# A change to a kernel

A Trainium2 kernel in raw Bass. Each change is traced through the code before it is run; then its result is given, and at the end why.

## The inputs

The reference program's inputs, by name, type and shape:

~~~text
x: float32 [3125, 128]
src: int32 [50000]
dst: int32 [50000]
edge_type_64: int32 [50000]
edge_weight1: float32 [50000, 1]
L0_gnn_W_in: float32 [128, 64]
L0_gnn_b_in: float32 [64]
L0_gnn_W_out: float32 [64, 128]
L0_gnn_b_out: float32 [128]
L1_gnn_weight: float32 [16, 128, 128]
L1_gnn_w_comp: float32 [64, 16]
L1_gnn_h_bias: float32 [128]
L1_gnn_loop_weight: float32 [128, 128]
~~~

## The kernel

This version passes the check below. Parts that the changes do not touch are left out, as marked.

~~~python
import itertools
from contextlib import ExitStack
import numpy as np
import concourse.bass as bass
from concourse import mybir
F32 = mybir.dt.float32
BF16 = mybir.dt.bfloat16
I32 = mybir.dt.int32
I16 = mybir.dt.int16
U16 = mybir.dt.uint16
ALU = mybir.AluOpType
ACT = mybir.ActivationFunctionType
AX = mybir.AxisListType
ds = bass.ds
P = 128
N = 3125
E = 50000
FEAT = 128
HID = 64
BASES = 16
TYPES = 64
# ... lines 22 to 25 left out
NT = -(-E // P)
TAIL = E - (NT - 1) * P
TC = -(-NT // P)
WIN = 16
WPG = P // WIN
STAGES = WPG // 2
NW = NG * WPG
HI = P // WIN
LO = NPAD // HI
S = NT + NW - 1
U = 10
TURNS = S // U
HALF = S // 2
RING = 4
IOTA_BANK = 7
IDLE_MM = 12
H_FROM = 4
TAIL_H = 22
ROWS = S // 2 + TURNS + NW + 1 + NT
CRING = 6
COEF_BANK = 6
SIXTH, SIXTH_SHIFT = 10923, 16
FREE_SHIFT, FREE_MASK = 12, 0xFF
LAST_SHIFT = 20
ROW = 2
# ... lines 51 to 59 stand in the diff
BANK_BITS = 3
GRING = 64
GSTEP = 4
BATCH = 5
STARTS = (0, 5, 10, 15, 19, 23, NG)
NB = len(STARTS) - 1
# ... lines 66 to 78 stand in the diff
OUT_PARTS = tuple((max(g - 4, 3), g) for g in range(NG, 3, -4)) + ((0, 3),)
# ... lines 80 to 85 stand in the diff
        self.made = 0
    def register(self):
        self.made += 1
        return self.engine.alloc_register(f"{self.name}{self.made}")
    def alu(self, a, b, op):
        out = self.register()
        self.engine.reg_alu(out, a, b, op)
        return out
    def new_word(self):
        self.word, self.left = self.register(), U - 1
        return self.word
    def first(self):
# ... lines 98 to 107 left out
        return self.total, self.engine.snap(self.total, donate=True, min_val=1, max_val=self.top)
    def place(self, total, ring):
        return self.engine.snap(self.alu(total, ring - 1, ALU.bitwise_and), donate=True, min_val=0, max_val=ring - 1)
def tiles_view(flat, c0, c1):
    return flat[c0 * P * P:c1 * P * P].rearrange("(c t e) -> t c e", t=P, e=P)
def build(nc, x, src, dst, etype, norm, W_in, b_in, W_out, b_out, weight, w_comp, h_bias, loop_w, out):
    assert TURNS * U == S
    ctx = ExitStack()
    with ctx:
        def sb(name, shape, dt):
# ... lines 118 to 124 stand in the diff
        h2_dram = nc.dram_tensor("h2_dram", (NPAD, FEAT), F32, kind="Internal").ap()
        CT = sb("CT", [P, NG, NPAD], BF16)
        u0 = sb("u0", [P, NG, PART], BF16)
        ohbuf = sb("ohbuf", [P, U * (P + LO)], BF16)
        acc = sb("acc", [P, NG, HID], F32)
        stage = sb("stage", [P, WPG, LO], BF16)
        keys = sb("keys", [P, 2 * S], F32)
        key2, loP = keys[:, 0:S].bitcast(I16), keys[:, S:2 * S]
        tab_count = sb("tab_count", [1, TURNS, ROW], I32)
        tab_end = sb("tab_end", [1, NW // 2], I32)
        dlP = sb("dlP", [P, S], F32)
        src_col = sb("src_col", [P, NT], I32)
# ... lines 137 to 143 left out
        norm_col = sb("norm_col", [P, NT + 1], F32)
        wc_sb = sb("wc_sb", [P, 2, BASES], F32)
        wc_parts = sb("wc_parts", [P, PARTS, 2, BASES], BF16)
        wc_rest = sb("wc_rest", [P, 2, BASES], F32)
        coef_out = sb("coef_out", [P, HALVES, CCH * BASES], F32)
        tab_sum = sb("tab_sum", [1, TURNS, 2], I32)
        tab_pair = sb("tab_pair", [1, TURNS], I32)
        tab_back = sb("tab_back", [1, NW // 2], I32)
        tab_tile = sb("tab_tile", [1, NT], U16)
        weights = sb("weights", [1, 2, U], F32)
        rings = u0[:, :, :].rearrange("p g k -> p (g k)")
        half = HU * (P + LO)
        halves = [ohbuf[:, 0:half], ohbuf[:, half:2 * half], rings[:, 0:half]]
# ... lines 157 to 163 stand in the diff
        x2b, h2b = between[:, 0:2], between[:, 2:4]
        at = [0]
        def carve_keys(n):
            at[0] += n
            assert at[0] <= 2 * S
            return keys[:, at[0] - n:at[0]]
        fT = carve_keys((BATCH + 1) // 2 * P)
        wout2 = carve_keys(2 * FEAT).rearrange("p (h f) -> p h f", h=2)
        bout = carve_keys(FEAT)
        stats2 = carve_keys(NG * 6).rearrange("p (g k) -> p g k", g=NG)
        mv2 = carve_keys(NG * 2).rearrange("p (g k) -> p g k", g=NG)
        late = CT[:, :, :].rearrange("p g n -> p (g n)").bitcast(F32)
        at = [0]
        def carve(n):
            at[0] += n
            assert at[0] <= late.shape[1]
            return late[:, at[0] - n:at[0]]
# ... lines 181 to 197 left out
        words = carve(TURNS * 2)
# ... lines 199 to 209 left out
        at[0] = TAIL_H * NPAD // 2
# ... lines 211 to 215 left out
        def rows_at(flat):
            ws, ts = flat[:, 0:S // 2].bitcast(I16), flat[:, S // 2:S // 2 + TURNS]
            ends = flat[:, S // 2 + TURNS:S // 2 + TURNS + NW + 1]
            return ws, ts, ends, flat[:, ROWS - NT:ROWS]
        rows = carve(ROWS)
        ws_s, ts_last, end_f, tile_f = rows_at(rows)
        after = CT[:, :, :].rearrange("p g n -> p (g n)").bitcast(F32)
        at2 = [0]
        def carve2(n):
            at2[0] += n
            assert at2[0] <= after.shape[1]
            return after[:, at2[0] - n:at2[0]]
        gring = carve2(GRING * FEAT).rearrange("p (r f) -> p r f", r=GRING)
        coef_flat = carve2(NT * BASES)
        coef = coef_flat.rearrange("p (t b) -> p t b", b=BASES)
        wrel = carve2(BASES * FEAT).rearrange("p (b o) -> p b o", b=BASES)
# ... lines 232 to 238 left out
        kpair = carve2(U * WIN * BASES).rearrange("p (u b d) -> p u b d", u=U, b=BASES)
        zsb = carve2(2 * P * BASES).rearrange("p (h b d) -> p h b d", h=2, b=BASES)
        at[0] = 0
        rows2 = carve_keys(ROWS)
        ws_r, ts_r, ends_r, tile_r = rows_at(rows2)
        bits = carve_keys(TURNS)
        ws_last = carve_keys(TURNS)
# ... lines 246 to 248 left out
        def carve_stage(n):
            at3[0] += n
            assert at3[0] <= stage_f.shape[1]
            return stage_f[:, at3[0] - n:at3[0]]
        ws_f = carve_stage(S)
        turn_i = carve_stage(TURNS + 1).bitcast(I32)
        turn_f = carve_stage(TURNS + 1)
        grp_f = carve_stage(TURNS + 1)
        begun = carve_stage(TURNS + 1)
# ... lines 258 to 283 left out
        cols_made = sem("cols_made")
        sums_read = sem("sums_read")
        counts_made = sem("counts_made")
        pool_t = sem("pool_t")
        parts_made = sem("parts_made")
        rel_tables = sem("rel_tables")
        rows_st = sem("rows_st")
        rows_in = sem("rows_in")
        slots_free = sem("slots_free")
        oh_ready = sem("oh_ready")
# ... lines 294 to 300 stand in the diff
        coef_st = [sem(f"coef_st{b}") for b in range(HALVES)]
        passed = sem("passed")
        deg_done = sem("deg_done")
        deg_cut = sem("deg_cut")
        u_ready = sem("u_ready")
        prop_done = sem("prop_done")
        prop_read = sem("prop_read")
        out_zero = sem("out_zero")
        ld_out = sem("ld_out")
# ... lines 310 to 343 left out
        def _(sp):
            sp.wait_ge(pool_c, 6)
            full = TC - 1
            rest = NT - 1 - full * P
            def load_rows(row, flat, signal):
                sp.dma_start(row[:, 0:full, :], tiles_view(flat, 0, full)).then_inc(signal, 16)
                sp.dma_start(row[0:rest, full, :],
                             flat[full * P * P:(NT - 1) * P].rearrange("(t e) -> t e", e=P)).then_inc(signal, 16)
                sp.dma_start(row[rest:rest + 1, full, 0:TAIL],
                             flat[(NT - 1) * P:E].rearrange("(t e) -> t e", t=1)).then_inc(signal, 16)
# ... lines 354 to 360 left out
            sp.dma_start(bin_sb[:], b_in.unsqueeze(0).broadcast_to([P, HID])).then_inc(ld_par, 16)
# ... lines 362 to 364 left out
            sp.dma_start(tiles_view(types_dram, 0, TC), type_b).then_inc(types_st, 16)
            sp.wait_ge(slots_listed, 1)
            sp.wait_ge(cols_made, 1)
            sp.dma_start(rows_dram, rows[0:1, :]).then_inc(rows_st, 16)
            sp.addr_align(BLOCK, offset=0, max_nops=0)
            def rows_out(first, last):
                with sp.Fori(first, last) as g:
                    for j in range(WPG):
                        if j % 2 == 0:
                            sp.wait_ge(staged, g * STAGES + (j // 2 + 1))
                        sp.dma_start(CT[WIN * j:WIN * (j + 1), ds(g, 1), :].rearrange("d a (h l) -> d (a h) l", h=HI),
                                     stage[:, j, :]).then_inc(ct_in[j // 2], 16)
            rows_out(0, TAIL_H)
            sp.wait_ge(hadded, H_TURNS)
            sp.wait_ge(rows_st, 16)
            rows_out(TAIL_H, NG)
# ... lines 381 to 386 left out
            sp.dma_start(bout, b_out.unsqueeze(0).broadcast_to([P, FEAT])).then_inc(ld_out, 16)
# ... lines 388 to 393 left out
                    sp.dma_start(x2b[:, b % 2, 0:SIZES[b] - 1, :],
                                 x[STARTS[b] * P:(NG - 1) * P].rearrange("(g p) f -> p g f", p=P)).then_inc(x_in[b % 2], 16)
                    sp.dma_start(x2b[0:N - (NG - 1) * P, b % 2, SIZES[b] - 1, :], x[(NG - 1) * P:N]).then_inc(x_in[b % 2], 16)
            load_x(0)
            load_x(1)
            for b in range(NB):
                if b == NB - 2:
                    sp.wait_ge(prop_done, LAYERS * NG)
                    sp.dma_start(wrel[:], weight.rearrange("b i o -> i b o")).then_inc(ld_two, 16)
# ... lines 403 to 409 stand in the diff
                sp.dma_start(batch_rows(x2_dram, b), x2b[:, b % 2, 0:SIZES[b]]).then_inc(x2_st[b % 2], 16)
                sp.wait_ge(h2_made, STARTS[b + 1])
                sp.dma_start(batch_rows(h2_dram, b), h2b[:, b % 2, 0:SIZES[b]]).then_inc(h2_st[b % 2], 16)
                if b + 2 < NB:
                    sp.wait_ge(x2_st[b % 2], 16 * (b // 2 + 1))
                    load_x(b + 2)
            sp.dma_start(coef[:, 0:NT - U, :].rearrange("p t b -> p (t b)"),
                         coef_dram[:, 0:(NT - U) * BASES]).then_inc(ld_coefs, 16)
            for b in range(2):
# ... lines 419 to 423 left out
            sp.addr_align(BLOCK, offset=0, max_nops=0)
            with sp.Fori(0, NT // GRING) as k:
# ... lines 426 to 428 left out
            for i in range(NT % GRING):
                sp.wait_ge(g_in[i], 16 * (NT // GRING + 1))
                sp.sem_inc(gathered, 1)
            for i, (lo, hi) in enumerate(OUT_PARTS):
                sp.wait_ge(out_ready, i + 1)
                whole = min(hi, N // P)
                sp.dma_start(out[lo * P:whole * P].rearrange("(g p) f -> p g f", p=P), h2[:, lo:whole, :]).then_inc(ost, 16)
# ... lines 436 to 439 left out
        def _(pool):
# ... lines 441 to 445 left out
            pool.memset(wc_sb[:], 0.0).then_inc(pool_c, 1)
            pool.iota(iota_i[:], pattern=[[1, S]], base=0, channel_multiplier=0).then_inc(pool_c, 1)
            pool.iota(tidx_i[:], pattern=[[P, TC]], base=0, channel_multiplier=1).then_inc(pool_c, 1)
            pool.memset(ident[:], 0.0).then_inc(pool_c, 1)
            pool.wait_ge(pool_c, 9)
            pool.affine_select(out=ident[:], in_=ident[:], compare_op=ALU.not_equal, fill=1.0, base=0,
                               pattern=[[-1, P]], channel_multiplier=1).then_inc(pool_c, 1)
            pool.memset(ones_bf[:], 1.0).then_inc(pool_c, 1)
            pool.memset(zeros[:], 0.0).then_inc(pool_c, 1)
# ... lines 455 to 485 stand in the diff
                ins.then_inc(pool_t, 1)
                if wait:
                    pool.wait_ge(pool_t, tabled[0])
            turn = lambda row: row[0:1, :].rearrange("p (c u) -> p c u", u=U)
            before = lambda hi: ends_r[0:1, 0:NW].rearrange("p (w k) -> p w k", k=2)[:, :, hi]
            pool.wait_ge(rows_in, 16)
            step_t(pool.iota(turn_i[0:1, :], pattern=[[U, TURNS + 1]], base=-1, channel_multiplier=0), False)
            step_t(pool.memset(grp_f[0:1, :], 0.0), False)
            step_t(pool.tensor_copy(ws_f[0:1, :], ws_r[0:1, :]))
            step_t(pool.tensor_copy(turn_f[0:1, :], turn_i[0:1, :]), False)
            step_t(pool.tensor_copy(ws_last[0:1, :], turn(ws_f)[:, :, U - 1]))
            step_t(pool.tensor_tensor(turn(ws_f), turn(ws_f), weights[:, 1].unsqueeze(1).broadcast_to([1, TURNS, U]), ALU.mult))
# ... lines 498 to 503 left out
            step_t(pool.tensor_scalar(tab_pair[:], bits[0:1, :], -1.0, float(NT + ((1 << U - 1) - 1 << BASE)),
# ... lines 505 to 509 left out
            for g in range(NG):
                step_t(pool.tensor_scalar(begun[0:1, :], turn_f[0:1, :], ends_r[0:1, g * WPG:g * WPG + 1], None, ALU.is_le))
                step_t(pool.tensor_tensor(grp_f[0:1, :], grp_f[0:1, :], begun[0:1, :], ALU.add))
            step_t(pool.tensor_scalar(begun[0:1, :], grp_f[0:1, :], 32.0, None, ALU.mult))
            step_t(pool.tensor_tensor(begun[0:1, 0:TURNS], begun[0:1, 0:TURNS], grp_f[0:1, 1:TURNS + 1], ALU.add))
            step_t(pool.tensor_copy(tab_sum[:, :, 1], begun[0:1, 0:TURNS]), False)
# ... lines 516 to 520 left out
            for b in range(NB):
                pool.wait_ge(x_in[b % 2], 16 * (b // 2 + 1) + (16 if b == NB - 1 else 0))
                rows = x2b[:, b % 2, 0:SIZES[b]]
                pool.tensor_tensor(rows, rows, bout.unsqueeze(1).broadcast_to([P, SIZES[b], FEAT]),
# ... lines 525 to 527 left out
            pool.wait_ge(cols_made, 2)
            place = pool.alloc_register("tile_place")
            def gather(j):
                tile = NT - 1 - j
# ... lines 532 to 536 left out
            for first in range(GRING, NT, GSTEP):
                last = min(first + GSTEP, NT) - 1
                freed = NT - 1 - (last - GRING)
                pool.load(place, tab_tile[0:1, freed:freed + 1])
                pool.wait_ge(pair_in, pool.snap(place, min_val=1, max_val=2 * S))
                pool.sem_inc(passed, 1)
                for j in range(first, last + 1):
                    gather(j)
        @block.vector
        def _(dve):
# ... lines 547 to 593 left out
            halves_of = lambda row: row[0:1, :].rearrange("p (n k) -> p n k", k=HU)
# ... lines 595 to 597 left out
            step(dve.scalar_tensor_tensor(bank_s[0:1, :], sixth_i[0:1, :], float(-CRING), ws_s[0:1, :], ALU.mult, ALU.add))
            step(dve.tensor_tensor(turn(banked), turn(bank_s), weights[:, 0].unsqueeze(1).broadcast_to([1, TURNS, U]),
                                   ALU.mult))
            step(dve.tensor_reduce(words[0:1, :], halves_of(banked), AX.X, ALU.add))
            step(dve.scalar_tensor_tensor(words[0:1, :], halves_of(ws_s)[:, :, HU - 1], float(1 << FREE_SHIFT), words[0:1, :],
                                          ALU.mult, ALU.add))
            step(dve.tensor_single_scalar(tab_count[:, :, 0:2], words[0:1, :].rearrange("p (c i) -> p c i", i=2),
                                          float(CRING << FREE_SHIFT), ALU.add), False)
# ... lines 606 to 609 left out
            twice = lambda rows: rows.unsqueeze(2).broadcast_to([P, HALF, 2])
# ... lines 611 to 621 left out
            def split_parts():
                dve.wait_ge(ld_par, 64)
                step(dve.tensor_copy(wc_parts[:, 0], wc_sb[:]))
                step(dve.tensor_tensor(wc_rest[:], wc_sb[:], wc_parts[:, 0], ALU.subtract))
                step(dve.tensor_copy(wc_parts[:, 1], wc_rest[:]))
                step(dve.tensor_tensor(wc_parts[:, 2], wc_rest[:], wc_parts[:, 1], ALU.subtract))
                dve.sem_inc(parts_made, 1)
            def make_means():
                dve.wait_ge(stats_made, 1)
                step(dve.tensor_single_scalar(less_mean, row_sums, -1.0 / FEAT, ALU.mult))
                dve.sem_inc(norm_made, 1)
            def make_scales():
                dve.wait_ge(stats_made, 2)
                step(dve.tensor_scalar(squares, squares, 1.0 / FEAT, EPS, ALU.mult, ALU.add))
                dve.sem_inc(norm_made, 1)
                dve.wait_ge(act_c, 1)
# ... lines 638 to 656 stand in the diff
                    col = slice(s, s + 1) if isinstance(s, int) else ds(s, 1)
                    if u % HU == 0:
                        if not isinstance(s, int) or s >= HALVES * HU:
                            dve.wait_ge(pairs_done, c * U + (u - (HALVES - 1) * HU))
                        cols = slice(s, s + HU) if isinstance(s, int) else ds(s, HU)
                        dve.tensor_tensor(ohA[h][:].rearrange("p u (k e) -> p u k e", e=2),
                                          iota16[:, 0:P].rearrange("p (k e) -> p k e", e=2).unsqueeze(1)
                                          .broadcast_to([P, HU, P // 2, 2]),
# ... lines 665 to 677 stand in the diff
                dve.tensor_copy(hT[:, 0:n * P], ps[:, 7, 0:n * P]).then_inc(hcopied, 1)
            def add_bias(q):
                n = min(4, NG - 4 * q)
                dve.wait_ge(hmul, q + 1)
# ... lines 682 to 717 stand in the diff
            dve.sem_inc(deg_cut, 1)
            step(dve.tensor_scalar(small[:, 3, :], deg, 0.0, None, ALU.is_gt), False)
            dve.wait_ge(act_c, 2 + NG)
            step(dve.reciprocal(small[:, 4, :], small[:, 4, :]))
            step(dve.tensor_tensor(dis[:], small[:, 4, :], small[:, 3, :], ALU.mult))
            def scaled(k, b):
                return v_tmp[:, k, 0:SIZES[b]], dis[:, STARTS[b]:STARTS[b + 1]].unsqueeze(2).broadcast_to([P, SIZES[b], HID])
            def thirds(u, b):
                rows = u[:, STARTS[b]:STARTS[b + 1], :].rearrange("p g (k h) -> p g k h", k=3)
# ... lines 727 to 736 left out
            def between_blocks(b):
# ... lines 738 to 747 left out
                gs = slice(STARTS[b], STARTS[b + 1])
# ... lines 749 to 781 left out
            pairs = Turn(dve, "pair", NT)
            def operands(c, first=False, nodes=ps[:, IOTA_BANK, 0:WIN], between=None):
                row = slice(TURNS - 1 - c, TURNS - c) if isinstance(c, int) else ds(c * -1 + (TURNS - 1), 1)
                dve.load(pairs.new_word(), tab_pair[0:1, row])
                counts = [pairs.first()]
                for u in range(U):
                    if u % 2 == 0:
# ... lines 789 to 792 left out
                        if not first:
                            dve.wait_ge(pairs2, c * U + (u + 2 - U))
                    total, tiles = counts[u]
                    back = U - 1 - u
                    dve.tensor_copy(gpair[:, u:u + 1, :], gring[:, ds(pairs.place(total, GRING), 1), :]).then_inc(pair_in, 1)
                    dl = dlP[:, back:S - U + back + 1]
                    dl = dl[:, S - U - c * U:S - U - c * U + 1] if isinstance(c, int) else dl[:, ds(c * -U + (S - U), 1)]
                    dve.scalar_tensor_tensor(kpair[:, u, :, :], nodes.unsqueeze(1).broadcast_to([P, BASES, WIN]), dl,
                                             coef_flat[:, ds(tiles * -BASES + NT * BASES, BASES)].unsqueeze(2)
                                             .broadcast_to([P, BASES, WIN]),
                                             ALU.is_equal, ALU.mult).then_inc(pair_in, 1)
                    if between is not None and u % 2 == 1:
                        between(u // 2)
            operands(0, first=True)
            dve.wait_ge(ld_coefs, 16)
            dve.addr_align(BLOCK, offset=0, max_nops=0)
            with dve.Fori(1, TURNS - 1) as c:
                operands(c)
            def add_x2(i):
                lo, hi = OUT_PARTS[i]
                dve.wait_ge(turned_back, i + 1)
                dve.tensor_tensor(h2[:, lo:hi, :], x2[:, lo:hi, :],
                                  ps[:, 6 + i % 2, 0:(hi - lo) * P].rearrange("p (g f) -> p g f", f=P),
                                  ALU.add).then_inc(out_ready, 1)
            dve.wait_ge(x2_in, 16)
            operands(TURNS - 1, nodes=iota16[:, 0:WIN], between=add_x2)
            for i in range(HU, len(OUT_PARTS)):
                add_x2(i)
        @block.tensor
        def _(pe):
# ... lines 823 to 828 left out
            for c in range(TC):
                last = pe.matmul(ps[:, 2, 0:NW], ones_bf[:], endM[:, c, :], start=(c == 0), stop=(c == TC - 1))
            last.then_inc(pe_setup, 1)
            for c in range(TC):
                n = min(P, NT - c * P)
                last = pe.matmul(ps[0:1, 5, c * P:c * P + n], af[:, c:c + 1], ident[:, 0:n], start=True, stop=True)
            last.then_inc(turned, 1)
            pe.wait_ge(src_made, 1)
            for c in range(TC):
                n = min(P, NT - c * P)
                last = pe.matmul(ps[:, 6, c * P:c * P + n], src_f[:, c, :], ident[:, 0:n], start=True, stop=True)
            last.then_inc(turned, 1)
            def pick(bank, parts):
                for h in range(2):
                    for k in parts:
                        for c in range(TC):
                            last = pe.matmul(ps[:, bank + h, 0:HALF], fields[:, k, c, :], onT[:, c, h * HALF:(h + 1) * HALF],
                                             start=(k == parts[0] and c == 0), stop=(k == parts[-1] and c == TC - 1))
                last.then_inc(pe_setup, 1)
# ... lines 848 to 852 left out
            pe.wait_ge(cols_made, 1)
            pick(4, (3, 4))
            pe.wait_ge(ld_norm, 16 * 3)
            for c in range(TC):
                n = min(P, NT + 1 - c * P)
                last = pe.matmul(ps[:, 7, c * P:c * P + n], norm_f[:, c, :], ident[:, 0:n], start=True, stop=True)
            last.then_inc(turned, 1)
            zb, zw = zeros[:, 0:P // 2].bitcast(BF16), zeros[:, 0:256].bitcast(BF16)
            for r in range(CRING):
                if r % 4 == 0:
                    pe.wait_ge(sums_read, r // 4 + 1)
                pe.matmul(ps[:, r, :], zb, zw, start=True, stop=True).then_inc(slots_free, 1 if r < CRING - 1 else CRING)
            pe.wait_ge(counts_made, 1)
            def turn_x(q):
                n = min(4, NG - 4 * q)
                pe.wait_ge(act_c, 1 + 4 * q + n)
                if q == 0:
                    pe.wait_ge(cols_made, 3)
                else:
                    pe.wait_ge(hadded, q)
                for i in range(n):
                    last = pe.transpose(ps[:, 7, i * P:(i + 1) * P], x_sb[:, 4 * q + i, :], ident[:])
                last.then_inc(htrans, 1)
            def times_w_in(q):
# ... lines 877 to 880 left out
                for i in range(n):
                    last = pe.matmul(ps[:, 7, i * HID:(i + 1) * HID], hT[:, i * P:(i + 1) * P],
                                     win_sb[:], start=True, stop=True)
                last.then_inc(hmul, 1)
            numbers = itertools.count()
            def fresh(name):
                return pe.alloc_register(f"{name}{next(numbers)}")
            def bank_of(word, place):
                bits = fresh("bank")
                if place == HU - 1:
                    pe.reg_alu(bits, word, LAST_SHIFT, ALU.logical_shift_right)
                    return psf[:, ds(pe.snap(bits, donate=True, min_val=0, max_val=CRING - 1) * 512, LO)]
                top = CRING - 1 << BANK_BITS * place
                pe.reg_alu(bits, word, (1 << BANK_BITS) - 1 << BANK_BITS * place, ALU.bitwise_and)
# ... lines 895 to 908 stand in the diff
                    if u % HU == 0:
                        pe.wait_ge(oh_ready, c * (U + 2) + (u // HU + 1) * (HU + 1))
                        free = fresh("free")
                        pe.reg_alu(high_bits, word, FREE_SHIFT, ALU.logical_shift_right)
                        pe.reg_alu(free, high_bits, FREE_MASK, ALU.bitwise_and)
# ... lines 914 to 937 stand in the diff
                        times_w_in(q)
# ... lines 939 to 948 stand in the diff
                for m in range(NG):
                    last = pe.matmul(ps[:, 7, m:m + 1], CT[:, k, m * P:(m + 1) * P], ones_bf[:, 0:1],
                                     start=False, stop=True, skip_group_check=True)
# ... lines 952 to 960 stand in the diff
                    add_degrees(k)
                added = ready
# ... lines 963 to 969 stand in the diff
                pe.wait_ge(acc_done, b + 1)
                if b:
                    pe.wait_ge(x2_added, b)
                for i in range(0, SIZES[b], 2):
                    n = min(2, SIZES[b] - i)
                    rows = acc[:, STARTS[b] + i:STARTS[b] + i + n, :].rearrange("p g h -> p (g h)")
                    last = pe.transpose(ps[0:n * HID, 6, i // 2 * P:(i // 2 + 1) * P], rows, ident[:])
                last.then_inc(acc_turned, 1)
            def times_w_out(b):
                pe.wait_ge(acc_copied, b + 1)
                for k in range(SIZES[b] // 2):
                    last = pe.matmul(ps[:, 7, k * 2 * P:(k + 1) * 2 * P], fT[:, k * P:(k + 1) * P],
                                     wout2[:].rearrange("p h f -> p (h f)"), start=True, stop=True)
                if SIZES[b] % 2:
                    last = pe.matmul(ps[:, 6, 3 * P:4 * P], fT[0:HID, 2 * P:3 * P], wout2[0:HID, 0, :],
                                     start=True, stop=True)
                last.then_inc(out_mm, 1)
            for layer in range(LAYERS):
                u = u0 if layer % 2 == 0 else u1
                for b in range(NB):
# ... lines 990 to 992 left out
                    def sums(i, lo, hi, onto_zeros=False, b=b, got=got):
                        m = STARTS[b] + i
                        at = (got % 2) * 1536 + i * SLOT
                        for k in range(lo, hi):
                            ins = pe.matmul(psf[:, at:at + PART], CT[:, k, m * P:(m + 1) * P], u[:, k, :],
# ... lines 998 to 1007 left out
                    elif layer == 0 and b == 1:
                        pass
                    elif b == 0:
# ... lines 1011 to 1031 left out
            for b in range(H_TURNS):
                if b >= 2:
                    pe.wait_ge(h2_copied, b - 1)
                for i in range(min(4, NG - 4 * b)):
                    last = pe.transpose(ps[:, RING + b % 2, i * P:(i + 1) * P], h2[:, 4 * b + i, :], ident[:])
                last.then_inc(h2_turned, 1)
            pe.wait_ge(h2_copied, H_TURNS)
            pe.wait_ge(ld_two, 48)
            def group_output(g):
                half = g % 2
                pe.wait_ge(zcopied, g * WPG + WPG)
                pe.wait_ge(routed, g + 1)
                bank = ps[:, ds(half + RING, 1), 0:P].rearrange("p a n -> p (a n)")
                for b in range(BASES):
                    rows = zsb[:, ds(half, 1), b, :].rearrange("p a d -> p (a d)")
                    pe.matmul(bank, wrel[:, b, :], rows, start=(b == 0), stop=False)
                pe.matmul(bank, loopw[:], h2T[:, ds(g * -P + (NG - 1) * P, P)], start=False, stop=True).then_inc(zgrp, 1)
# ... lines 1049 to 1052 left out
            def sum_pairs(c, between=None):
                n = TURNS - 1 - c if isinstance(c, int) else c * -1 + (TURNS - 1)
                pe.load([summed.new_word(), groups_reg], tab_sum[0:1, slice(n, n + 1) if isinstance(c, int) else ds(n, 1), :]
                        .rearrange("p c k -> p (c k)"))
                counts = [summed.first()]
                for u in range(U):
# ... lines 1059 to 1064 left out
                    pe.matmul(ps[:, ds(summed.place(counts[u][0], RING), 1), 0:WIN * BASES], gpair[:, u, :],
                              kpair[:, u, :, :].rearrange("p b d -> p (b d)"), start=False, stop=True,
                              skip_group_check=True).then_inc(pairs2, 1)
                    if between is not None and u % 2 == 1:
                        between(u // 2)
            def complete_groups():
# ... lines 1071 to 1074 left out
                with pe.If(done < now):
                    with pe.Fori(done, now) as g:
# ... lines 1077 to 1079 left out
            def turn_back(i):
                lo, hi = OUT_PARTS[i]
                pe.wait_ge(routed, 2 + NG - lo)
                if i >= 2:
                    pe.wait_ge(out_ready, i - 1)
                for g in range(lo, hi):
                    last = pe.transpose(ps[:, 6 + i % 2, (g - lo) * P:(g - lo + 1) * P],
                                        relu_out[:, g * P:(g + 1) * P], ident[:])
                last.then_inc(turned_back, 1)
            pe.addr_align(BLOCK, offset=0, max_nops=0)
            with pe.Fori(0, TURNS - 1) as c:
                sum_pairs(c)
                complete_groups()
            assert OUT_PARTS[-2][0] * WPG >= U
            turn_back(0)
            turn_back(1)
            assert len(OUT_PARTS) == HU + 2
            sum_pairs(TURNS - 1, between=lambda pair: turn_back(pair + 1) if pair else None)
            pe.reg_alu(done_reg, groups_reg, 31, ALU.bitwise_and)
            with pe.Fori(pe.snap(done_reg, min_val=0, max_val=NG - 1), NG) as g:
# ... lines 1100 to 1102 left out
        def _(act):
# ... lines 1104 to 1111 left out
            act.copy(tile_f[0:1, :], ps[0:1, 5, 0:NT]).then_inc(cols_made, 1)
# ... lines 1113 to 1115 left out
            act.copy(src_col[:], ps[:, 6, 0:NT]).then_inc(cols_made, 1)
            act.wait_ge(ld_x, 32)
            for g in range(NG):
                last = act.activation(passed_on[:, g, :], x_sb[:, g, :], ACT.Copy, accum_out=row_sums[:, g:g + 1])
            last.then_inc(stats_made, 1)
            act.wait_ge(turned, 3)
            act.copy(norm_col[:], ps[:, 7, 0:NT + 1]).then_inc(cols_made, 1)
            act.wait_ge(norm_made, 1)
            for g in range(NG):
                last = act.activation(passed_on[:, g, :], x_sb[:, g, :], ACT.Square, bias=less_mean[:, g:g + 1],
                                      accum_out=squares[:, g:g + 1])
            last.then_inc(stats_made, 1)
# ... lines 1128 to 1134 left out
            wreg = [act.alloc_register(f"end{i}") for i in range(WPG // 2)]
# ... lines 1136 to 1140 left out
            def copy_windows(g, phase, first=False):
                act.load(last_ends, tab_end[0:1, slice(0, STAGES) if first else ds(g * STAGES, STAGES)])
                for i in range(STAGES):
                    act.reg_alu(pair_end, last_ends[i], MASK, ALU.bitwise_and)
                    act.wait_ge(pairs_done, act.snap(pair_end, min_val=1, max_val=S))
                    if not first:
                        act.wait_ge(ct_in[i], g * 32)
                    bank = (phase * WPG + 2 * i) % CRING
                    act.copy(stage[:, 2 * i:2 * i + 2, :], ps[:, bank:bank + 2, 0:LO]).then_inc(staged, 1)
                    act.wait_ge(staged, g * STAGES + (i + 1))
                    act.copy(ps[:, bank:bank + 2, 0:LO], zeros[:].unsqueeze(1).broadcast_to([P, 2, LO])).then_inc(slots_free, 2)
            copy_windows(0, 0, first=True)
            act.addr_align(BLOCK, offset=0, max_nops=0)
            assert (NG - 1) % 3 == 0 and 3 * WPG % CRING == 0
            with act.Fori(0, (NG - 1) // 3) as q:
# ... lines 1156 to 1169 left out
            def make_h2(b):
                act.wait_ge(x2_made, b + 1)
                gs = slice(STARTS[b], STARTS[b + 1])
# ... lines 1173 to 1186 left out
            for b in range(H_TURNS):
# ... lines 1188 to 1191 left out
            def copy_sums(k, half):
                n = WPG // 2
                first = (NG - 1 - k) * n if isinstance(k, int) else k * -n + (NG - 1) * n
                act.load(wreg, tab_back[0:1, slice(first, first + n) if isinstance(k, int) else ds(first, n)])
                for i in range(WPG):
                    j = WPG - 1 - i
                    bank = -j % RING
                    act.wait_ge(pairs2, window_end(j))
                    act.copy(zsb[:, half, :, j * WIN:(j + 1) * WIN],
                             ps[:, bank, 0:WIN * BASES].rearrange("p (b d) -> p b d", b=BASES)).then_inc(zcopied, 1)
                    act.wait_ge(zcopied, k * WPG + (i + 1))
                    act.copy(ps[:, bank, 0:WIN * BASES], zeros[:, 0:WIN * BASES]).then_inc(slots2, 1)
            def route(k, half):
                act.wait_ge(zgrp, k + 1)
                at = slice((NG - 1 - k) * P, (NG - k) * P) if isinstance(k, int) else ds(k * -P + (NG - 1) * P, P)
                act.activation(relu_out[:, at], ps[:, RING + half, 0:P], ACT.Relu, bias=hb[:, 0:1]).then_inc(routed, 1)
            copy_sums(0, 0)
            copy_sums(1, 1)
            act.addr_align(BLOCK, offset=0, max_nops=0)
            with act.Fori(1, NG // 2) as q:
                for half in range(2):
                    route(q * 2 + (half - 2), half)
                    copy_sums(q * 2 + half, half)
# ... lines 1215 to 1224 left out
def norm_scales(dve, step, mv, small, lo, hi):
    step(dve.reciprocal(small[:, 0, lo:hi], small[:, 0, lo:hi]))
    step(dve.scalar_tensor_tensor(small[:, 1, lo:hi], mv[:, lo:hi, 0], -1.0, small[:, 0, lo:hi], ALU.mult, ALU.mult))
_ORDER = ("x", "src", "dst", "edge_type_64", "edge_weight1", "L0_gnn_W_in", "L0_gnn_b_in", "L0_gnn_W_out",
          "L0_gnn_b_out", "L1_gnn_weight", "L1_gnn_w_comp", "L1_gnn_h_bias", "L1_gnn_loop_weight")
def kernel(**inputs):
# ... lines 1231 to 1234 left out
    for name in _ORDER:
# ... lines 1236 to 1239 left out
        args.append(nc.dram_tensor(name, a.shape, mybir.dt.from_np(a.dtype), kind="ExternalInput").ap())
    out = nc.dram_tensor("out", (N, FEAT), F32, kind="ExternalOutput").ap()
    build(nc, *args, out)
    return run_bass_kernel_spmd(nc, [arrays], core_ids=[0]).results[0]["out"]
~~~

## The check

Each version is built for the chip and then run in the instruction-level simulator with its race detector on. The run must end, and the outputs must be finite and agree with the reference within bounds. A version can fail by a data race, a semaphore race, a deadlock, NaN or inf, wrong values, a read of memory that it has not written, or a refusal by the build. The simulator fills memory that was never written with NaN and refuses most reads of bytes that still belong to an earlier tile. The race detector takes semaphore waits and drains, with what follows from them, as order. Queue order serves between TensorE's matmuls and transposes, except in the row-tile case below; on another engine it does not order a compute instruction's write after an earlier compute instruction's read, whatever the distance. It also counts as data races, when nothing orders them, two engines on one PSUM bank and 32-partition quadrant, reads included; two matmuls from different row tiles of one tiling mode into one bank and quadrant; and two Pool instructions in which different Q7 cores both read or both write the same 16 partitions, the cores being counted from each operand's start partition. A wait on an engine's compute instruction covers its earlier compute instructions. Most reads of SBUF or PSUM bytes last written under another tensor's name are refused, padding included.

## Change 1, to the kernel above

~~~diff
--- before.py
+++ after.py
@@ -51,9 +51,8 @@
 FAR = 4095
 FIELDS = 5
 CCH = 8
-COEF_MM = 6
-COEF_TYPES, COEF_OUT = 4, 9
 CHALF = CCH * P // 2
+CBUFS, CLAG = 4, 2
 PARTS = 3
 HALVES = 3
 HU = U // 2
@@ -66,13 +65,17 @@
 SIZES = tuple(hi - lo for lo, hi in zip(STARTS, STARTS[1:]))
 assert all(n % 2 == 0 or n == BATCH for n in SIZES)
 PC0 = 12
-CT_TURNS = -(-NT // CCH)
+CHUNKS = -(-NT // CCH)
 DEG_FROM = NT // U + 2
 H_TURNS = -(-NG // 4)
 PART = 3 * HID
 BASE = 10
 MASK = (1 << BASE) - 1
 BLOCK = 256
+COEF_AT = (2, 7)
+COEF_TURNS = -(-CHUNKS // len(COEF_AT))
+COEF_FROM = TURNS - 1 - COEF_TURNS
+assert CHUNKS + CLAG <= (COEF_TURNS + 1) * len(COEF_AT)
 assert max(S, NW, NT) <= MASK and NW % RING == 0 and RING == 4
 assert all(w * SIXTH >> SIXTH_SHIFT == w // CRING for w in range(NW)) and CRING <= 1 << BANK_BITS
 assert NW + CRING <= FREE_MASK
@@ -80,6 +83,10 @@
 SLOT = 256
 DIV, DIV_SHIFT = 5243, 21
 assert N * DIV < 1 << 24 and all(n * DIV >> DIV_SHIFT == n // LO for n in range(N))
+def chunk_at(c, u):
+    if c < COEF_FROM or u not in COEF_AT:
+        return None
+    return (c - COEF_FROM) * len(COEF_AT) + COEF_AT.index(u)
 class Turn:
     def __init__(self, engine, name, top):
         self.engine, self.name, self.top = engine, name, top
@@ -118,7 +125,7 @@
             return ctx.enter_context(nc.sbuf_tensor(name, shape, dt))
         def sem(name):
             return ctx.enter_context(nc.semaphore(name))
-        coef_dram = nc.dram_tensor("coef_dram", (P, CT_TURNS * CCH * BASES), F32, kind="Internal").ap()
+        coef_dram = nc.dram_tensor("coef_dram", (P, CHUNKS * CCH * BASES), F32, kind="Internal").ap()
         types_dram = nc.dram_tensor("types_dram", (TC * P * P,), BF16, kind="Internal").ap()
         rows_dram = nc.dram_tensor("rows_dram", (1, ROWS), F32, kind="Internal").ap()
         x2_dram = nc.dram_tensor("x2_dram", (NPAD, FEAT), F32, kind="Internal").ap()
@@ -157,7 +164,7 @@
         ohA = [h[:, 0:HU * P].rearrange("p (u k) -> p u k", u=HU) for h in halves]
         ohB = [h[:, HU * P:].rearrange("p (u k) -> p u k", u=HU) for h in halves]
         u1 = ohbuf[:, 0:NG * PART].rearrange("p (g k) -> p g k", g=NG)
-        cbuf = rings[:, half:half + HALVES * CHALF].rearrange("p (b e) -> p b e", b=HALVES)
+        cbuf = rings[:, half:half + CBUFS * CHALF].rearrange("p (b e) -> p b e", b=CBUFS)
         ps = ctx.enter_context(nc.psum_tensor("ps", [P, 8, 512], F32))
         psf = ps[:, :, :].rearrange("p b n -> p (b n)")
         between = ohbuf[:, 0:4 * 2 * BATCH * P].bitcast(F32).rearrange("p (k g f) -> p k g f", k=4, g=BATCH)
@@ -294,7 +301,7 @@
         pairs_done = sem("pairs_done")
         staged = sem("staged")
         ct_in = [sem(f"ct_in{r}") for r in range(STAGES)]
-        et_in = [sem(f"et_in{b}") for b in range(HALVES)]
+        et_in = [sem(f"et_in{b}") for b in range(CBUFS)]
         typed = sem("typed")
         coef_mm = sem("coef_mm")
         coef_cp = sem("coef_cp")
@@ -403,7 +410,7 @@
                     sp.dma_start(loopw[:], loop_w).then_inc(ld_two, 16)
                     sp.dma_start(hb[:], h_bias.unsqueeze(1)).then_inc(ld_two, 16)
                     for b3 in range(HALVES):
-                        sp.wait_ge(coef_st[b3], 16 * ((CT_TURNS + 2 - b3) // HALVES))
+                        sp.wait_ge(coef_st[b3], 16 * ((CHUNKS + 2 - b3) // HALVES))
                     sp.dma_start(coef[:, NT - U:NT, :].rearrange("p t b -> p (t b)"),
                                  coef_dram[:, (NT - U) * BASES:NT * BASES]).then_inc(ld_coef, 16)
                 sp.wait_ge(x2_made, b + 1)
@@ -455,31 +462,25 @@
             for u in range(U):
                 pool.memset(weights[:, 0, u:u + 1], float(1 << (BANK_BITS * (u % HU) if u % HU < HU - 1 else LAST_SHIFT))).then_inc(pool_c, 1)
                 pool.memset(weights[:, 1, u:u + 1], float(1 << BASE + U - 2) if u == U - 1 else -float(1 << BASE + max(u - 1, 0))).then_inc(pool_c, 1)
-            def load_types(c, b):
+            def load_types(c):
                 lo = c * (CCH * P)
-                span = slice(lo, lo + CCH * P) if isinstance(c, int) else ds(lo, CCH * P)
-                pool.dma_start(cbuf[:, b, :], types_dram[span].rearrange("(h e) -> h e", h=2).unsqueeze(0)
-                               .broadcast_to([TYPES, 2, CHALF])).then_inc(et_in[b], 16)
-            def reload_types(c, b):
-                pool.wait_ge(coef_mm, c - (HALVES - 1))
-                load_types(c, b)
-            def store_coefs(c, b):
+                pool.dma_start(cbuf[:, c % CBUFS, :], types_dram[lo:lo + CCH * P].rearrange("(h e) -> h e", h=2).unsqueeze(0)
+                               .broadcast_to([TYPES, 2, CHALF])).then_inc(et_in[c % CBUFS], 16)
+            def reload_types(c):
+                pool.wait_ge(coef_mm, c - (CBUFS - 1))
+                load_types(c)
+            def store_coefs(c):
                 pool.wait_ge(coef_cp, c + 1)
                 at = c * (CCH * BASES)
-                span = slice(at, at + CCH * BASES) if isinstance(c, int) else ds(at, CCH * BASES)
-                pool.dma_start(coef_dram[:, span], coef_out[:, b]).then_inc(coef_st[b], 16)
+                pool.dma_start(coef_dram[:, at:at + CCH * BASES], coef_out[:, c % HALVES]).then_inc(coef_st[c % HALVES], 16)
             pool.wait_ge(types_st, 16)
-            for c in range(HALVES):
-                load_types(c, c)
-            reload_types(HALVES, 0)
-            assert (CT_TURNS - 1 - HALVES) % HALVES == 0
-            pool.addr_align(BLOCK, offset=0, max_nops=0)
-            with pool.Fori(0, (CT_TURNS - 1 - HALVES) // HALVES) as q:
-                for j in range(HALVES):
-                    reload_types(q * HALVES + (j + 1 + HALVES), (j + 1) % HALVES)
-                    store_coefs(q * HALVES + j, j)
-            for c in range(CT_TURNS - HALVES, CT_TURNS + 1):
-                store_coefs(c - 1, (c - 1) % HALVES)
+            for c in range(CBUFS):
+                load_types(c)
+            for c in range(CHUNKS + CLAG):
+                if c >= CLAG:
+                    store_coefs(c - CLAG)
+                if c + CBUFS < CHUNKS:
+                    reload_types(c + CBUFS)
             tabled = [0]
             def step_t(ins, wait=True):
                 tabled[0] += 1
@@ -638,19 +639,20 @@
                 step(dve.reciprocal(small[:, 0, :], small[:, 0, :]))
                 step(dve.tensor_tensor(small[:, 1, :], less_mean, small[:, 0, :], ALU.mult))
                 dve.sem_inc(norm_made, 1)
-            def type_rows(c, b, loaded):
-                dve.wait_ge(et_in[b], loaded)
+            def type_rows(c):
+                b = c % CBUFS
+                dve.wait_ge(et_in[b], 16 * (c // CBUFS + 1))
                 dve.tensor_scalar(cbuf[:, b, :], cbuf[:, b, :], typ[:, 0:1], None, ALU.is_equal).then_inc(typed, 1)
-            def finish_coefs(c, b, stored):
+            def finish_coefs(c):
+                b, at = c % HALVES, c % CLAG * CCH * BASES
                 dve.wait_ge(coef_mm, c + 1)
-                if stored is not None:
-                    dve.wait_ge(coef_st[b], stored)
-                tiles = slice(c * CCH, (c + 1) * CCH) if isinstance(c, int) else ds(c * CCH, CCH)
+                if c >= HALVES:
+                    dve.wait_ge(coef_st[b], 16 * (c // HALVES))
                 dve.tensor_tensor(coef_out[:, b].rearrange("p (h i b) -> p i h b", h=2, b=BASES),
-                                  ps[:, COEF_BANK, 0:CCH * BASES].rearrange("p (i h b) -> p i h b", h=2, b=BASES),
-                                  norm_col[:, tiles].rearrange("p (h i) -> p i h", h=2).unsqueeze(3)
+                                  ps[:, COEF_BANK, at:at + CCH * BASES].rearrange("p (i h b) -> p i h b", h=2, b=BASES),
+                                  norm_col[:, c * CCH:(c + 1) * CCH].rearrange("p (h i) -> p i h", h=2).unsqueeze(3)
                                   .broadcast_to([P, CCH // 2, 2, BASES]), ALU.mult).then_inc(coef_cp, 1)
-            def onehots(c, phase, loaded=None, stored=None, coefs=True):
+            def onehots(c, phase):
                 for u in range(U):
                     h = (2 * phase + u // HU) % HALVES
                     s = c * U + u
@@ -665,13 +667,12 @@
                                           key2.rearrange("p (s e) -> p s e", e=2)[:, cols, :].unsqueeze(2)
                                           .broadcast_to([P, HU, P // 2, 2]), ALU.is_equal).then_inc(oh_ready, 1)
                     dve.tensor_scalar(ohB[h][:, u % HU, :], iota16[:], loP[:, col], None, ALU.is_equal).then_inc(oh_ready, 1)
-                    if u == COEF_TYPES and loaded is not None:
-                        type_rows(c, phase, loaded)
-                    if u == COEF_OUT and coefs:
-                        finish_coefs(c - 1, (phase - 1) % HALVES, stored)
-            onehots(0, 0, 16, coefs=False)
-            split_parts()
-            dve.wait_ge(cols_made, 3)
+                    n = chunk_at(c, u) if isinstance(c, int) else None
+                    if n is not None and n < CHUNKS:
+                        type_rows(n)
+                    if n is not None and CLAG <= n < CHUNKS + CLAG:
+                        finish_coefs(n - CLAG)
+            onehots(0, 0)
             def copy_turned(q):
                 n = min(4, NG - 4 * q)
                 dve.wait_ge(htrans, q + 1)
@@ -682,36 +683,29 @@
                 dve.tensor_tensor(acc[:, 4 * q:4 * q + n, :],
                                   ps[:, 7, 0:n * HID].rearrange("p (g h) -> p g h", h=HID),
                                   bin_sb[:, :].unsqueeze(1).broadcast_to([P, n, HID]), ALU.add).then_inc(hadded, 1)
-            for c in range(1, HALVES + 1):
-                onehots(c, c % HALVES, 16 * (c // HALVES + 1), 16 if c > HALVES else None)
+            for c in range(1, H_FROM + 1):
+                if c == H_FROM:
+                    make_scales()
+                onehots(c, c % HALVES)
                 if c == 1:
                     make_means()
-            make_scales()
-            onehots(HALVES + 1, 1, 32, 16)
-            first = HALVES + 2
-            peeled = -(-(H_FROM + 2 * H_TURNS + 1 - first) // HALVES)
-            assert H_FROM >= HALVES + 1 and (H_FROM + 2 * H_TURNS + 1) * U <= (TAIL_H + 1) * WPG + CRING
-            for c in range(first, first + peeled * HALVES):
-                onehots(c, c % HALVES, 16 * (c // HALVES + 1), 16 * ((c - 1) // HALVES))
+            first = H_FROM + 2 * H_TURNS + 1
+            assert (H_FROM + 2 * H_TURNS + 1) * U <= (TAIL_H + 1) * WPG + CRING
+            for c in range(H_FROM + 1, first):
+                onehots(c, c % HALVES)
                 q, odd = divmod(c - H_FROM, 2)
                 if odd and 0 <= q < H_TURNS:
                     copy_turned(q)
                 if not odd and 0 < q <= H_TURNS:
                     add_bias(q - 1)
+            split_parts()
             dve.addr_align(BLOCK, offset=0, max_nops=0)
-            assert (CT_TURNS - first) % HALVES == 2
-            with dve.Fori(peeled, (CT_TURNS - first) // HALVES) as q:
+            looped = (COEF_FROM - first) // HALVES
+            with dve.Fori(0, looped) as q:
                 for j in range(HALVES):
-                    phase = (first + j) % HALVES
-                    onehots(q * HALVES + (first + j), phase, q * 16 + 16 * ((first + j) // HALVES + 1),
-                            q * 16 + 16 * ((first + j - 1) // HALVES))
-            for c in range(CT_TURNS - 2, CT_TURNS + 1):
-                onehots(c, c % HALVES, 16 * (c // HALVES + 1) if c < CT_TURNS else None, 16 * ((c - 1) // HALVES))
-            dve.addr_align(BLOCK, offset=0, max_nops=0)
-            assert (TURNS - CT_TURNS - 1) % HALVES == 0
-            with dve.Fori(0, (TURNS - CT_TURNS - 1) // HALVES) as q:
-                for j in range(HALVES):
-                    onehots(q * HALVES + (CT_TURNS + 1 + j), (CT_TURNS + 1 + j) % HALVES, coefs=False)
+                    onehots(q * HALVES + (first + j), (first + j) % HALVES)
+            for c in range(first + looped * HALVES, TURNS):
+                onehots(c, c % HALVES)
             dve.wait_ge(deg_done, 1)
             deg = ps[:, 7, 0:NG]
             step(dve.tensor_scalar(small[:, 2, :], deg, 1.0, None, ALU.max))
@@ -895,14 +889,12 @@
                 return psf[:, ds(pe.snap(bits, donate=True, min_val=0, max_val=top) * (512 >> BANK_BITS * place), LO)]
             count_words = [pe.alloc_register(f"count_word{i}") for i in range(4)]
             high_bits = pe.alloc_register("high_bits")
-            def count_pairs(c, phase, coefs=True, pair=None):
-                if pair is None:
-                    pe.load(count_words[0:2], tab_count[0:1, slice(c, c + 1) if isinstance(c, int) else ds(c, 1), :]
+            def count_pairs(c, phase, odd):
+                if not odd:
+                    n = min(2, TURNS - c) if isinstance(c, int) else 2
+                    pe.load(count_words[0:2 * n], tab_count[0:1, slice(c, c + n) if isinstance(c, int) else ds(c, n), :]
                             .rearrange("p c i -> p (c i)"))
-                elif not pair:
-                    n = min(2, TURNS - c)
-                    pe.load(count_words[0:2 * n], tab_count[0:1, c:c + n, :].rearrange("p c i -> p (c i)"))
-                words = count_words[2:4] if pair else count_words[0:2]
+                words = count_words[2:4] if odd else count_words[0:2]
                 for u in range(U):
                     h = (2 * phase + u // HU) % HALVES
                     word = words[u // HU]
@@ -914,24 +906,27 @@
                         pe.wait_ge(slots_free, pe.snap(free, donate=True, min_val=1, max_val=FREE_MASK))
                     pe.matmul(bank_of(word, u % HU), ohA[h][:, u % HU, :], ohB[h][:, u % HU, :], start=False,
                               stop=True, skip_group_check=True).then_inc(pairs_done, 1)
-                    if coefs and u == COEF_MM:
-                        if isinstance(c, int) and c == 0:
+                    m = chunk_at(c, u) if isinstance(c, int) else None
+                    if m is not None and m < CHUNKS:
+                        if m == 0:
                             pe.wait_ge(parts_made, 1)
-                            pe.wait_ge(cols_made, 2)
-                        else:
-                            pe.wait_ge(coef_cp, c)
-                        pe.wait_ge(typed, c + 1)
+                            pe.wait_ge(cols_made, 3)
+                        if m >= CLAG:
+                            pe.wait_ge(coef_cp, m - CLAG + 1)
+                        pe.wait_ge(typed, m + 1)
+                        at = m % CLAG * CCH * BASES
                         for i in range(CCH // 2):
                             n = 2 * BASES
                             for k in range(PARTS):
-                                last = pe.matmul(ps[:, COEF_BANK, i * n:(i + 1) * n], cbuf[:, phase, i * P:(i + 1) * P],
+                                last = pe.matmul(ps[:, COEF_BANK, at + i * n:at + (i + 1) * n],
+                                                 cbuf[:, m % CBUFS, i * P:(i + 1) * P],
                                                  wc_parts[:, k].rearrange("p h b -> p (h b)"), start=(k == 0),
                                                  stop=(k == PARTS - 1))
                         last.then_inc(coef_mm, 1)
-            assert (CT_TURNS - 1) % HALVES == 0
-            peeled = -(-(H_FROM + 2 * H_TURNS) // HALVES)
-            for c in range(1 + peeled * HALVES):
-                count_pairs(c, c % HALVES)
+            peeled = H_FROM + 2 * H_TURNS
+            assert peeled % 2 == 0
+            for c in range(peeled):
+                count_pairs(c, c % HALVES, c % 2)
                 q, odd = divmod(c - H_FROM, 2)
                 if 0 <= q < H_TURNS:
                     if odd:
@@ -939,10 +934,11 @@
                     else:
                         turn_x(q)
             pe.addr_align(BLOCK, offset=0, max_nops=0)
-            looped = (DEG_FROM - 1) // HALVES
-            with pe.Fori(peeled, looped) as q:
-                for j in range(1, HALVES + 1):
-                    count_pairs(q * HALVES + j, j % HALVES)
+            period = 2 * HALVES
+            looped = (min(COEF_FROM, DEG_FROM) - peeled) // period
+            with pe.Fori(0, looped) as q:
+                for j in range(period):
+                    count_pairs(q * period + (peeled + j), (peeled + j) % HALVES, j % 2)
             def add_degrees(k):
                 for r in range(STAGES):
                     pe.wait_ge(ct_in[r], 32 * (k + 1))
@@ -952,9 +948,8 @@
                 return last
             pe.matmul(ps[:, 7, :], zb, zw, start=True, stop=True)
             added = 0
-            assert looped * HALVES % 2 == 1
-            for c in range(1 + looped * HALVES, TURNS):
-                count_pairs(c, c % HALVES, coefs=c < CT_TURNS, pair=c % 2)
+            for c in range(peeled + looped * period, TURNS):
+                count_pairs(c, c % HALVES, c % 2)
                 ready = max(c - DEG_FROM + 1, 0) * (NG - 2) // (TURNS - DEG_FROM)
                 assert ready * WPG <= max(c * U - NT, 0)
                 for k in range(added, ready):
@@ -963,7 +958,7 @@
             for k in range(added, NG):
                 last = add_degrees(k)
             last.then_inc(deg_done, 1)
-            pe.wait_ge(coef_cp, CT_TURNS)
+            pe.wait_ge(coef_cp, CHUNKS)
             for _ in range(IDLE_MM):
                 pe.matmul(ps[:, COEF_BANK, :], zb, zw, start=True, stop=True)
             def turn_acc(b):
~~~

### Trace

1. Diff hunks in order.
- Constants: `COEF_MM`, `COEF_TYPES` and `COEF_OUT` go. `CBUFS, CLAG = 4, 2`, `COEF_AT = (2, 7)` and `COEF_FROM` come, and `CT_TURNS` becomes `CHUNKS`.
- `chunk_at(c, u)` maps a place in the turns to a chunk number.
- `coef_dram` has the same shape. `cbuf` goes from 3 to 4 slots in `u0`, and `et_in` from 3 to 4 semaphores. SP's `coef_st` totals are respelled.
- Pool: loads, reloads and stores are unrolled (`et_in`, `coef_mm`, `coef_cp`, `coef_st`).
- DVE: `type_rows` and `finish_coefs` take a chunk number, and `finish_coefs` reads at a column offset in bank 6. `split_parts` moves, `wait_ge(cols_made, 3)` is removed, and the loops are recut.
- PE: `count_pairs` always pairs its word loads. Coefficient matmuls go to `at = m % CLAG * CCH * BASES` in bank 6 and wait one chunk further back. The loops are recut, so bank 7 is zeroed earlier.

2. Numbers. NT = 391, NW = 200, S = 590, TURNS = 59 and CHUNKS = 49. COEF_TURNS = 25 and COEF_FROM = 33. The new assert reads 51 <= 52. Chunk places run from n = 0 at (turn 33, u 2) through n = 48 at (57, 2) to n = 51 at (58, 7). The last finish is chunk 48 at n = 50, place (58, 2).

3. Does the fourth `cbuf` slot fit? `half` = 5 * 528 = 2640, plus 4 * 512 gives 4688. `rings` holds 25 * 192 = 4800. It fits, and both are under the name `u0`. The layer's later writes of `u0` follow `deg_done`, which PE raises after chunk 48's matmuls at turn 57.

4. Slot reuse. `reload_types(c + 4)` waits `coef_mm >= c + 1`, which means chunk c, in the same slot, has been consumed. DVE's `et_in` wait for chunk 0 is 16, for chunk 4 it is 32, and for chunk 48 (slot 0) it is 208 = 13 loads. Only one load per semaphore is in flight, because the reload follows the matmul, which follows `typed`, which follows the earlier `et_in` wait. No mixed counts occur.

5. `coef_out`. `finish_coefs(c)` waits `coef_st[c % 3] >= 16 * (c // 3)`. For c = 3 that is 16, the store of chunk 0. SP's totals are 17, 16 and 16 stores, which matches 49 chunks dealt over three semaphores.

6. Is `norm_col` still ordered with the removed DVE wait? ACT's copy raises `cols_made` to 3. PE waits `pe.wait_ge(cols_made, 3)` at m = 0, and DVE waits `coef_mm` before reading. The chain holds.

7. Loops. DVE: `first` = 19, `looped` = 4 covers turns 19 to 30, and Python covers 31 to 58. PE: `peeled` = 18, `looped` = (33 - 18) // 6 = 2 covers 18 to 29, and Python covers 30 to 58. No chunk place falls inside a `Fori`, and an odd turn always follows its even turn's load. At c = 58, `n = min(2, 1)` loads two words.

8. Bank 7 is zeroed after turn 29 on PE. DVE's last `add_bias(6)` comes after `onehots(18)`, and PE has waited on `oh_ready` for later turns, which covers it. This closes.

9. Could the waits deadlock? DVE at place n waits for chunk n - 2's matmuls, one turn back. PE at place m waits `coef_cp >= m - 1`, which is the finish DVE does at its own place m. PE never needs a later DVE place, and Pool's reload of chunk m + 1 needs only `coef_mm >= m - 2`. `parts_made` comes after turn 18, well before turn 33. No cycle appears.

10. Bank 6. Chunk m's columns start at 0 for even m and at 128 for odd m, 128 fp32 columns each. Both halves lie in the single 512-column bank `COEF_BANK`. Different columns are therefore used, but bank and quadrants are shared. By the Trainium skill's PSUM page, a TensorE write and a VectorE read on one bank and quadrant collide even at disjoint columns, and the hardware does not arbitrate.

11. Question: is chunk m's matmul ordered against `finish_coefs(m - 1)`? Take m = 1, at PE place (33, 7).
- PE waits before it: `coef_cp` is not waited at all, since m < CLAG. `typed >= 2` is raised at DVE (33, 7). `oh_ready >= 33 * 12 + 12` covers DVE only through turn 33.
- `finish_coefs(0)` runs at n = 2, DVE place (34, 2), later than all of these. So PE does not wait for the read.
- In the other direction, `finish_coefs(0)` waits `coef_mm >= 1`, which is chunk 0 only. DVE's latest `pairs_done` wait is at u = 0 of turn 34: 340 + 0 - 10 = 330. Chunk 1's matmuls follow pair 337 (count 338), so that wait does not cover them.
- `type_rows(2)`, just before it, waits `et_in[2] >= 16`, an initial load that waits on no chunk.
Nothing orders the two.

12. Middle trip, m = 20 at place (43, 2). PE waits `coef_cp >= 19`, which covers chunks 0 to 18, then `typed >= 21`. `finish_coefs(19)` is at DVE (43, 7). It waits `coef_mm >= 20` (chunks 0 to 19), and the last `pairs_done` wait is 430 - 5 = 425, while chunk 20 follows pair 432. Its `coef_st[1] >= 96` is the store of chunk 16. Pool issued that store after `coef_mm >= 18` at most. `type_rows(21)` waits the load issued after `coef_mm >= 18`. Still unordered, so DVE reads columns 128 to 255 of bank 6 while PE may write columns 0 to 127.

13. Last trip, m = 48 at (57, 2). `finish_coefs(47)` at (57, 7) waits `coef_mm >= 48`, and chunk 48 raises 49. The pair is open again. `finish_coefs(48)` itself is ordered, and the idle matmuls follow `coef_cp >= 49`. The removed version waited `coef_cp >= c` before chunk c, which kept the bank exclusive. The lag of two gives that up.

14. Remaining: DVE `tensor_tensor` takes one PSUM operand and writes SBUF, and each matmul writes 32 columns inside one bank. Each `start=True` clears written-bits over the bank, but each group of three is consecutive and finished groups keep their data. Values stay right where no collision occurs.

15. Weighing. Buffers, counts, shapes and deadlock close. The open fault is PE writing bank 6 for chunk m against DVE reading bank 6 for chunk m - 1, in all four quadrants, with no semaphore path either way, for every m from 1 to 48. The check counts that as a data race. The forecast is a PSUM bank race, met around turns 33 and 34.

Verdict before the run: it fails with a data race (chance of passing: 5 in 100).

### Result

The version failed with a data race.

~~~text
PsumBankConflict: PSUM bank conflict (core 0): PE WRITE(ps) and the earlier DVE READ(ps) both use PSUM bank 6, partitions 0-31, and nothing orders them: the earlier instruction is DVE instruction #486 and engine PE is only synchronized with DVE instructions through #480.
Prior Instruction I-3197 : DVE TensorTensor wait:S[coef_mm]>=1 out=[dt.float32@coef_out_set:[[384, 128], [16, 4], [64, 2], [1, 16]]] in=[dt.float32@ps_set+3072:[[4096, 128], [1, 128]], dt.float32@norm_col_set:[[392, 128], [1, 4], [4, 2], [0, 16]]] op=AluOpType.mult  update:S[coef_cp]++1
Current Instruction I-7701 :  PE Matmult wait:S[typed]>=2 out=[dt.float32@ps_set+3200:[[4096, 128], [1, 32]]] in=[dt.bfloat16@wc_parts_set:[[96, 128], [1, 32]], dt.bfloat16@u0_set+3152:[[4800, 128], [1, 128]]] start_tensor_calc=True stop_tensor_calc=False tile_size=(128, 128) tile_position=(0, 0) 
~~~

## Trying a fix

Step 11 found it: I-3197 is `finish_coefs(0)`, waiting `coef_mm` >= 1, and I-7701 is chunk 1's first matmul, waiting `typed` >= 2, at bank 6 byte offset 3200. DVE #486 lies beyond #480. One bank admits one chunk, so the lag `CLAG` must be 1.

~~~diff
--- before.py
+++ after.py
@@ -53,5 +53,5 @@
 CCH = 8
 CHALF = CCH * P // 2
-CBUFS, CLAG = 4, 2
+CBUFS, CLAG = 4, 1
 PARTS = 3
 HALVES = 3
~~~

Before chunk m, PE now waits `coef_cp >= m`, and `finish_coefs(m - 1)` moves to place m, needing only PE's place m - 1. That orders every read before the next write without a cycle. All column offsets become 0. The assert reads 50 <= 52; the last finish falls at (57, 7), and Pool still makes 49 stores. The late placement and four `cbuf` slots remain. Left-out uses of `u0` or bank 7 could hide a second fault. Chance of passing: 88 in 100.

The patched version passed the check.

The run confirms that the later wait orders the reads of bank 6; no chip ran the patched version. It cures the fault, giving up the overlap of chunk m's matmuls with `finish_coefs(m - 1)`. "byte offset 3200" is false: the message counts fp32 elements, 3072 + 128. "One bank admits one chunk" and "must be 1" are too strong: `coef_cp >= m` at lag 2 also orders the pair, with two chunks' columns in the bank. "needing only PE's place m - 1" omits the `coef_st` wait from chunk 3.

## Why change 1 failed

The deciding rule is that one PSUM bank and quadrant may not be in use by two engines at once. It stands in the message and in the Trainium skill's PSUM page. By that page a chip would be harmed too: where the accesses overlap, the error is raised and reads mostly come back wrong, even at disjoint columns. The kernel before the change was protected by `pe.wait_ge(coef_cp, c)`.

The trace in hindsight. The forecast was right, and step 11 decided it on exactly the reported pair. Its `oh_ready` bound agrees with the message. The pairs of steps 12 and 13 (chunk 20 with 19, chunk 48 with 47) follow from the same lines but were not reported, since the check stopped at the first. The closures on `cbuf` slots, `coef_st` counts and deadlock were not settled by the failing run. The patched version keeps the four `cbuf` slots, the `coef_st` counts and the `cols_made` wait of 3, and passes the check with them.

To carry over. When a PSUM buffer is split in two so that a TensorE producer may run one step ahead of a VectorE reader, check that the halves lie in different banks (or quadrants). Accesses by two engines to separate columns of one bank and quadrant still need a wait that orders them, one way or the other.
